# A change to a kernel

A Trainium2 kernel in raw Bass. Each change is traced through the code before it is run; then its result is given, and at the end why.

## The inputs

From the reference program:

~~~python
kernel_name = 'mk_flamingo_gated_d2_seqx_r8_4b876e'
~~~

The reference program's inputs, by name, type and shape:

~~~text
x: float32 [16, 128, 128]
ctx_1024: float32 [16, 77, 128]
g_xattn: float32 [2]
g_ffn: float32 [2]
L0_xattn_W: float32 [128, 128]
L0_xattn_b: float32 [128]
L0_ffn_input_ids: int32 [2, 64]
L0_ffn_gate_w: float32 [16, 128]
L0_ffn_gate_b: float32 [16]
L0_ffn_w13: float32 [16, 128, 128]
L0_ffn_w2: float32 [16, 128, 64]
L0_ffn_w13_s: float32 [128, 128]
L0_ffn_w2_s: float32 [128, 64]
L1_xattn_Wq: float32 [128, 128]
L1_xattn_bq: float32 [128]
L1_xattn_Wk: float32 [128, 128]
L1_xattn_bk: float32 [128]
L1_xattn_Wv: float32 [128, 128]
L1_xattn_bv: float32 [128]
L1_xattn_Wo: float32 [128, 128]
L1_xattn_bo: float32 [128]
L1_ffn_router_w: float32 [8, 128]
L1_ffn_up_proj: float32 [8, 128, 256]
L1_ffn_down_proj: float32 [8, 128, 128]
~~~

## The kernel

This version passes the check below. Parts that the changes do not touch are left out, as marked.

~~~python
from contextlib import ExitStack
import concourse.bass as bass
from concourse import mybir
F32 = mybir.dt.float32
F32R = mybir.dt.float32r
ALU = mybir.AluOpType
ACT = mybir.ActivationFunctionType
AX = mybir.AxisListType.X
P = 128
NB = 16
S = 77
GB = 4
NG = NB // GB
GT = GB * P
GS = GB * S
# ... lines 16 to 18 left out
HK = NH * S
NU = 2
UH = NH // NU
UK = UH * S
UD = UH * HD
CU = -(-UK // P)
NC = NU * CU
VW = 3 * HD
EPS = 1e-5
START = 1
# ... lines 29 to 37 left out
def chunk_head(c):
    return c % CU * P // S
def value_pieces():
    out = []
    for h in range(NH):
        k = 0
        while k < S:
            at = h % UH * S + k
            n = min(S - k, P - at % P)
# ... lines 47 to 56 left out
def flamingo(nc, x, ctx, g_xattn, g_ffn, w0, b0, gate_w, gate_b, w13, w2, w13_s, w2_s,
             wq, bq, wk, bk, wv, bv, wo, bo, router_w, up, down, ident, vs_seed, out):
    with ExitStack() as stack:
        at = [16512]
        def sb(name, shape, dt=F32, offset=None):
# ... lines 62 to 64 left out
            if offset is None:
# ... lines 66 to 72 left out
        def sem(name):
            return stack.enter_context(nc.semaphore(name))
        X = sb("X", [P, NB * P])
        xh = sb("xh", [P, 2 * GT], F32R)
        xl = sb("xl", [P, 2 * GT], F32R)
        xf = sb("xf", [P, GT], F32, place["xl"])
        KS = sb("KS", [P, NB * HK], F32R)
        wraw = sb("wraw", [P, 4, P], F32, place["KS"])
        w13raw = sb("w13raw", [P, 17 * P], F32, place["KS"] + 16 * P)
        w2raw = sb("w2raw", [P, NB * 64 + 128], F32, place["KS"] + 16 * P + 4 * 17 * P)
        VS = sb("VS", [P, NB, NC * VW])
# ... lines 84 to 88 left out
        sg = sb("sg", [P, 2, GT])
        hb = sb("hb", [P, 2, GT])
        hs = sb("hs", [64, GT])
        PX = sb("PX", [P, 2, HK], F32, place["sg"])
        kr = sb("kr", [P, NHG, NB * S])
        QS = sb("QS", [P, NHG * GT], F32R, place["kr"])
        VX = sb("VX", [P, 2 * NC * P + 320], F32, place["kr"] + 4 * NHG * GT)
        CN = sb("CN", [P, NB, P])
        upraw = sb("upraw", [P, 8 * 2 * P], F32, place["CN"])
        cT = sb("cT", [P, NB * S])
        downw = sb("downw", [P, 8, P], F32, place["cT"])
        MT = sb("MT", [P, NB * S + 48])
        pt = sb("pt", [P, NC * P], F32, place["MT"])
        Vn = sb("Vn", [P, NB, P])
        bctx = sb("bctx", [1, NB * S])
        ct = sb("ct", [P, GT], F32R, place["bctx"])
        selB = sb("selB", [P, 16, 64], F32R, place["Vn"])
        selD = sb("selD", [16, 8], F32R)
        ql = sb("ql", [P, GT], F32R, place["ct"])
        RK = sb("RK", [P, NHG, 6, 32], F32R)
        RQ = sb("RQ", [P, NHG, 5, 32], F32R, None)
        I = sb("I", [P, P])
        xn = sb("xn", [P, GT])
# ... lines 112 to 115 left out
        graw = sb("graw", [24, P])
# ... lines 117 to 121 left out
        PA = sb("PA", [P, GS], F32, place["sg"] + 3 * 1280)
        ptA = sb("ptA", [S, GT], F32, place["sg"] + 4 * 1280)
        qf = sb("qf", [P, GT], F32, place["W2T"])
        qh = sb("qh", [P, GT], F32R, place["W2T"] + 4 * GT)
# ... lines 126 to 128 left out
        bvr = sb("bvr", [P, P])
        tgbo = sb("tgbo", [P, P])
        gbr = sb("gbr", [P, 16])
        mask4 = sb("mask4", [P, HG])
        ones = sb("ones", [1, P])
        cols = sb("cols", [P, 4])
        tg = sb("tg", [P, 4])
# ... lines 136 to 141 left out
        asum = sb("asum", [P, 3, GB])
        cmx = sb("cmx", [P, NHG, HG])
        lgT = sb("lgT", [16, GT], F32, place["bctx"] + 4 * GT)
# ... lines 145 to 153 left out
        rsm = sb("rsm", [P, 2, GB])
        comb = sb("comb", [P, GB, 16])
        CH = sb("CH", [P, GB, 32], F32R)
        assert at[0] <= 229344, at[0]
        bank = [psum(f"bank{i}") for i in range(5)]
        Ybank = psum("Ybank", (P, 2 * 512))
        Tb = psum("Tb")
# ... lines 161 to 168 stand in the diff
        d_set = sem("d_set")
        tg_rdy = sem("tg_rdy")
        su_mm, su_a, su_d = map(sem, ("su_mm", "su_a", "su_d"))
        stats, aggr, var_rdy, rstd_rdy, xn_rdy, xnT, xh_rdy, xl_rdy, x_done = map(sem, (
            "stats", "aggr", "var_rdy", "rstd_rdy", "xn_rdy", "xnT", "xh_rdy", "xl_rdy", "x_done"))
        a_sc, a_max, a_exp, a_ptr, a_ptc, a_sum, a_rec, a_r, a_pv = map(sem, (
            "a_sc", "a_max", "a_exp", "a_ptr", "a_ptc", "a_sum", "a_rec", "a_r", "a_pv"))
        v_mm, v_done, k_mm, k_f, k_h, k_l, rk_mm, kr_done, ks_done = map(sem, (
            "v_mm", "v_done", "k_mm", "k_f", "k_h", "k_l", "rk_mm", "kr_done", "ks_done"))
        route = {n: sem("route_" + n) for n in (
            "mm", "act", "lgT", "exp", "mx", "sub", "score", "vals", "top", "keep", "rep", "msk", "w", "sum", "rec",
            "comb", "hi", "lo", "tr", "rdy")}
        q_mm, q_f, q_h, q_l, qs_mm, qs_done, bo_add = map(sem, (
            "q_mm", "q_f", "q_h", "q_l", "qs_mm", "qs_done", "bo_add"))
        c_sc, c_mx, c_sub, c_exp, c_tr, c_ev, c_pv, c_sum, c_rs, c_norm, c_wo, c_fin = map(sem, (
            "c_sc", "c_mx", "c_sub", "c_exp", "c_tr", "c_ev", "c_pv", "c_sum", "c_rs", "c_norm", "c_wo", "c_fin"))
        vs_zero, vx_rdy, wo_rdy = sem("vs_zero"), sem("vx_rdy"), sem("wo_rdy")
        up_split = sem("up_split")
        stored = sem("stored")
        mB = Moe("B", 1, 16, 4, 8, 1, 2.5, 4, 0, 0)
        mD = Moe("D", 3, 8, 2, 8, 0, 1.0, 8, 8, 4)
        for m in (mB, mD):
            m.g_done, m.u_done = sem(m.name + "_gate"), sem(m.name + "_up")
            m.c_done, m.dn = sem(m.name + "_spread"), sem(m.name + "_down")
            m.s_done, m.t2 = sem(m.name + "_silu"), sem(m.name + "_gated")
            m.h_done = sem(m.name + "_hidden")
            m.us_done, m.ss_done = sem(m.name + "_s_up"), sem(m.name + "_s_silu")
        mB.wh, mB.wl, mB.wd, mB.sel, mB.vals, mB.rep, mB.keep = WBH, WBL, W2T, selB, valsB, repB, keepB
        mD.wh, mD.wl, mD.wd, mD.sel, mD.vals, mD.rep, mD.keep = UPH, UPL, downw, selD, valsD, repD, keepD
        mB.gcol, mB.ucol = (lambda k: k * P), (lambda k: (8 + k) * P)
        mD.gcol, mD.ucol = (lambda k: 2 * k * P), (lambda k: (2 * k + 1) * P)
        mB.gw, mD.gw = 0, 16
        mB.crow, mD.crow = 96, 0
        mB.spread = lambda k: selB[96:P, 2 * k:2 * k + 2, :].rearrange("p e i -> p (e i)")
        mD.spread = lambda k: selD[:, k:k + 1].to_broadcast([16, P])
        mB.tg, mD.tg = 2, 3
        passed = {e: sem(f"passed_{n}") for e, n in (
# ... lines 206 to 209 left out
        def slot(g):
            return (g % 2) * GT
        pieces = value_pieces()
        block = stack.enter_context(nc.Block())
        @block.sync
        def _(sp):
            def load_x(g, signal):
                sp.dma_start(X[:, g * GT:(g + 1) * GT].rearrange("p (b d) -> p b d", b=GB),
                             x[g * GB:(g + 1) * GB].rearrange("b t d -> t b d")).then_inc(signal, 16)
# ... lines 219 to 233 stand in the diff
            sp.wait_ge(vs_zero, 1)
            sp.wait_ge(v_done, NG)
            for h, c, row, key, n in pieces:
                col = c * VW + (h % UH - chunk_head(c)) * HD
                sp.dma_start(VS[row:row + n, :, col:col + HD],
                             Vn[key:key + n, :, h * HD:(h + 1) * HD]).then_inc(in_vs, 16)
            sp.wait_ge(a_pv, START + NG)
            sp.wait_ge(rk_mm, START + NG * NHG)
            sp.dma_start(upraw[:].rearrange("p (e n) -> p e n", e=8),
                         up.rearrange("e k n -> k e n")).then_inc(in_up, 16)
            sp.dma_start(downw[:], down.rearrange("e k n -> k e n")).then_inc(in_up, 16)
            sp.wait_ge(ks_done, NG * NHG * HG)
            for n in range(2):
                sp.dma_start(VX[:, n * NC * P:(n + 1) * NC * P], vs_seed).then_inc(in_seed, 16)
            for g in range(NG):
                sp.wait_ge(x_done, START + mD.x_base + g + 1)
                sp.dma_start(out[g * GB:(g + 1) * GB].rearrange("b t d -> t b d"),
                             X[:, g * GT:(g + 1) * GT].rearrange("p (b d) -> p b d", b=GB)).then_inc(stored, 16)
# ... lines 252 to 259 stand in the diff
            nc.gpsimd.memset(keepB[:], LOW)
            nc.gpsimd.memset(keepD[:], LOW)
# ... lines 262 to 268 stand in the diff
            def spread_keys(g):
                for s in range(NHG):
                    keys = kr[:, s, bass.ds(g * GS, GS)].rearrange("p (b k) -> p b k", b=GB)
                    dst = KS[:, bass.ds(g * (GB * HK), GB * HK)].rearrange(
                        "p (b s h k) -> p b s h k", b=GB, s=NHG, h=HG)[:, :, s]
                    for h in range(HG):
                        nc.gpsimd.tensor_tensor(dst[:, :, h], keys,
# ... lines 276 to 282 stand in the diff
            with pool.Fori(0, NG) as g:
                inv_std(NG + g + 2)
                spread_keys(g)
            def split_up(n):
                part = bass.ds(n * 512, 512)
                nc.gpsimd.tensor_copy(UPH[:, part], upraw[:, part]).then_inc(up_split, 1)
                wait_apart(pool, up_split, 2 * n + 1)
                nc.gpsimd.tensor_tensor(UPL[:, part], upraw[:, part], UPH[:, part].bitcast(F32),
                                        ALU.subtract).then_inc(up_split, 1)
            def add_bo(g):
                wait_apart(pool, xn_rdy, 2 * NG + g + 1)
                xg = X[:, bass.ds(g * GT, GT)].rearrange("p (b d) -> p b d", b=GB)
                nc.gpsimd.tensor_tensor(xg, xg, tgbo[:].unsqueeze(1).to_broadcast([P, GB, P]),
                                        ALU.add).then_inc(bo_add, 1)
            def place_values(n, par, first=False):
                if not first:
                    wait_apart(pool, c_pv, START + n - 1)
                src = VS[:, bass.ds(n, 1), :].rearrange("p a (u j d) -> p (a u) j d", u=NU, j=CU)
                step = 2 * P + 3 * HD
                half = CU * P + UD
                for j in (0, 1):
                    at = par * NC * P + j * P + chunk_head(j) * HD
                    dst = VX[:, at:at + NU * half].rearrange("p (u r) -> p u r", u=NU)[:, :, 0:2 * step]
                    dst = dst.rearrange("p u (i r) -> p u i r", i=2)[:, :, :, 0:VW]
                    nc.gpsimd.tensor_copy(dst, src[:, :, j:j + 3:2, :])
                for u in range(NU):
                    at = par * NC * P + u * half + 4 * P + chunk_head(4) * HD
                    i = nc.gpsimd.tensor_copy(VX[:, at:at + 2 * HD], src[:, u, 4, 0:2 * HD])
                i.then_inc(vx_rdy, 1)
            def c_body(g, nxt, last):
                add_bo(g)
                for t in range(GB):
                    if not (last and t == GB - 1):
                        place_values(GB * g + t + 1, (t + 1) % 2)
                    if t == 0:
                        inv_std(nxt)
# ... lines 319 to 323 left out
            pool.wait_ge(mB.dn, START + NG * mB.H)
            pool.wait_ge(in_up, 32)
            with pool.Fori(0, NG - 1) as g:
                c_body(g, 2 * NG + g + 2, False)
            c_body(NG - 1, 3 * NG + 1, True)
            with pool.Fori(0, NG - 1) as g:
                inv_std(3 * NG + g + 2)
        @block.tensor
        def _(pe):
            mm, tr = nc.tensor.matmul, nc.tensor.transpose
            for s in (rk_mm, a_ptr, a_pv, mB.dn, mD.dn, c_tr, c_pv, c_wo):
                pe.sem_inc(s, START)
            pe.wait_ge(in_id, 16)
            pe.wait_ge(in_ctx, 16)
            for g in range(NG):
# ... lines 339 to 354 stand in the diff
                    pe.wait_ge(su_d, 1)
                if g == 3:
                    pe.wait_ge(su_d, 2)
                mm(bC[g][0:1, 0:GS], cols[:, 0:1], cT[:, g * GS:(g + 1) * GS],
                   start=True, stop=True).then_inc(su_mm, 1)
            pe.wait_ge(in_w13, 16 * 6)
            for n in range(5):
# ... lines 362 to 365 left out
                for j in range(4 * n, min(17, 4 * n + 4)):
                    i = tr(bank[n][:, j % 4 * P:j % 4 * P + P], w13raw[:, j * P:(j + 1) * P], I[:])
                i.then_inc(su_mm, 1)
            def norm_T(n):
                pe.wait_ge(xn_rdy, n)
                for t in range(GB):
                    i = tr(Tb[:, t * P:(t + 1) * P], xn[:, t * P:(t + 1) * P], I[:])
# ... lines 373 to 376 left out
            for n in range(3):
                pe.wait_ge(su_a, 11 + n)
                pe.wait_ge(su_d, 7 + n)
                for j in range(4 * n, min(9, 4 * n + 4)):
                    i = tr(bank[n][:, j % 4 * P:j % 4 * P + P], w2raw[:, j * P:(j + 1) * P], I[:])
                i.then_inc(su_mm, 1)
            for g in range(NG):
# ... lines 384 to 386 left out
                for t in range(GB):
                    b = g * GB + t
                    i = mm(bVn[g][0:S, t * P:(t + 1) * P], cT[:, b * S:(b + 1) * S], WX[:, 1, :], start=True, stop=True)
                i.then_inc(v_mm, 1)
            bT, bK, bO, bV = bank[1], bank[2], bank[4], (bank[0], bank[3])
            def a_scores(g):
# ... lines 393 to 395 left out
                for t in range(GB):
                    i = mm(Ybank[:, bass.ds(slot(g) + t * S, S)], xf[:, t * P:(t + 1) * P],
                           MT[:, bass.ds(g * GS + t * S, S)], start=False, stop=t == GB - 1, skip_group_check=True)
                i.then_inc(a_sc, 1)
            def a_keys(g):
                mm(bK[:, 0:GS], WX[:, 0, :], cT[:, bass.ds(g * GS, GS)], start=True, stop=True).then_inc(k_mm, 1)
            def a_repeat(g):
                pe.wait_ge(k_l, g + 1)
                for s in range(NHG):
                    pe.wait_ge(kr_done, START + NHG * g + max(0, s - 1))
                    mm(bV[s % 2][:, 0:GS], RK[:, s, 2:6, :].rearrange("p a b -> p (a b)"), kh[:], start=True, stop=False)
                    mm(bV[s % 2][:, 0:GS], RK[:, s, 0:4, :].rearrange("p a b -> p (a b)"), kl[:],
                       start=False, stop=True).then_inc(rk_mm, 1)
            def a_probs_T(g):
                pe.wait_ge(a_exp, g + 1)
                pe.wait_ge(a_ptc, START + g)
                for t in range(GB):
                    i = tr(bT[0:S, t * P:(t + 1) * P], PA[:, t * S:(t + 1) * S], I[:])
                i.then_inc(a_ptr, 1)
            def a_mix(g):
                pe.wait_ge(a_ptc, START + g + 1)
                pe.wait_ge(x_done, START + g)
                for t in range(GB):
                    i = mm(bO[:, t * P:(t + 1) * P], ptA[:, t * P:(t + 1) * P],
                           CN[0:S, bass.ds(g * GB + t, 1), :].rearrange("p a d -> p (a d)"), start=True, stop=True)
                i.then_inc(a_pv, 1)
            pe.wait_ge(built, 1)
            pe.wait_ge(d_set, 1)
            pe.wait_ge(v_done, NG)
            pe.wait_ge(su_a, 18)
# ... lines 426 to 443 stand in the diff
                i.then_inc(inc, 1)
            def m_up(m, g, k, ring=True):
                if ring:
                    pe.wait_ge(m.t2, m.units * g + k - 1)
                if k == 0:
                    pe.wait_ge(xl_rdy, m.lo_base + g + 1)
                split3(Gb[k % 2][:], (m.wh, m.wl), m.gcol(k), slot(g), m.g_done)
# ... lines 451 to 456 left out
            def m_down(m, g, k):
                wait_apart(pe, m.h_done, START + m.H * g + k + 1)
                if k == 0:
                    pe.wait_ge(x_done, START + m.x_base + g - 1)
# ... lines 461 to 466 left out
            def m_logits(m, g):
                pe.wait_ge(xl_rdy, m.lo_base + g + 1)
                for n, (wp, xp) in enumerate(((GWH, xh), (GWH, xl), (GWL, xh))):
                    i = mm(Tb[0:m.E, :], wp[:, m.gw:m.gw + m.E], xp[:, bass.ds(slot(g), GT)], start=n == 0, stop=n == 2)
                i.then_inc(route["mm"], 1)
            def m_logits_T(m, g):
                wait_apart(pe, route["act"], m.route_base + g + 1)
                for t in range(GB):
                    i = tr(Tb[:, t * m.E:(t + 1) * m.E], lgT[0:m.E, t * P:(t + 1) * P], I[0:m.E, 0:m.E])
                i.then_inc(route["lgT"], 1)
            def m_route_T(m, g):
                pe.wait_ge(route["lo"], m.route_base + g + 1)
                for t in range(GB):
                    i = tr(Tb[0:2 * m.E, t * P:(t + 1) * P], CH[:, t, 0:2 * m.E].bitcast(F32), I[:])
                i.then_inc(route["tr"], 1)
            def m_body(m, g, nxt):
                more = nxt is not None and nxt[1] is m
                m_spread(m, g, 0)
                for k in range(m.units):
                    if k + 2 < m.units:
                        m_up(m, g, k + 2)
                    elif more:
# ... lines 489 to 495 left out
                    if nxt is not None and k == 1:
                        norm_T(nxt[0])
                    if nxt is not None and nxt[1] is not None and k == 3:
                        m_logits(nxt[1], nxt[2])
                    if nxt is not None and nxt[1] is not None and k == 4:
                        m_logits_T(nxt[1], nxt[2])
                    if nxt is not None and nxt[1] is not None and k == m.units - 2:
# ... lines 503 to 514 stand in the diff
                m_body(m, g, (NG + g + 2, m, g + 1))
            m_body(m, NG - 1, (2 * NG + 1, None, 0))
            bS3 = [bank[0], bank[1], bank[2], bank[0]]
            bR = bank[3]
            bP = [bank[4], Ybank[:, 0:GT], bank[4]]
            bOut = Ybank[:, GT:2 * GT]
            def c_query(g):
                pe.wait_ge(xl_rdy, NG + g + 1)
                for n, (wp, xp) in enumerate(((WQH, xh), (WQH, xl), (WQL, xh))):
                    i = mm(Tb[:], wp[:], xp[:, bass.ds(slot(g), GT)], start=n == 0, stop=n == 2)
# ... lines 525 to 532 left out
            def c_scores(g, t, s):
# ... lines 534 to 540 left out
                q = QS[:, s * GT + t * P:s * GT + (t + 1) * P]
                mm(bS3[s][:, 0:HG * S], q, KS[:, bass.ds(n * HK + s * HG * S, HG * S)],
                   start=True, stop=True).then_inc(c_sc, 1)
            need = [2, 4, 4]
            def c_transpose(g, t, r):
# ... lines 546 to 548 left out
                for c in range(4 * r, min(NC, 4 * r + 4)):
                    w = chunk_rows(c)
                    i = tr(bP[r][0:w, c % 4 * P:c % 4 * P + P], PX[:, t % 2, chunk_col(c):chunk_col(c) + w], I[:])
# ... lines 552 to 570 left out
            def c_body(g, first, last):
                for t in range(GB):
# ... lines 573 to 595 left out
                    if t == 1:
                        if not last:
                            c_query(g + 1)
                        else:
                            m_logits(mD, 0)
                    if t == 2 and last:
                        m_logits_T(mD, 0)
# ... lines 603 to 607 left out
            pe.wait_ge(x_done, START + 2 * NG)
            pe.wait_ge(mB.h_done, START + NG * mB.H)
# ... lines 610 to 612 left out
            with pe.Fori(1, NG - 1) as g:
# ... lines 614 to 622 left out
            m_up(m, 0, 1, ring=False)
            with pe.Fori(0, NG - 1) as g:
                m_body(m, g, (3 * NG + g + 2, m, g + 1))
            m_body(m, NG - 1, None)
        @block.scalar
        def _(act):
            A = nc.scalar.activation
# ... lines 630 to 648 stand in the diff
            act.wait_ge(su_mm, 5)
            A(WQH[:], bank[4][:, 0:P], ACT.Copy).then_inc(su_a, 1)
            A(WX[:].rearrange("p a d -> p (a d)"), bank[4][:, P:4 * P], ACT.Copy).then_inc(su_a, 1)
            for g in range(NG):
                act.wait_ge(su_mm, 7 + g)
                A(MT[:, g * GS:(g + 1) * GS], bank[g][:, 0:GS], ACT.Copy).then_inc(su_a, 1)
            act.wait_ge(in_small, 16 * 5)
            A(tg[:], tg[:], ACT.Tanh).then_inc(tg_rdy, 1)
            act.wait_ge(in_col, 32)
            A(cols[:, 1:2], cols[:, 1:2], ACT.Copy, scale=QSCALE).then_inc(tg_rdy, 1)
            for n in range(5):
                act.wait_ge(su_mm, 15 + n)
                w = (min(17, 4 * n + 4) - 4 * n) * P
                A(WBH[:, 4 * n * P:4 * n * P + w], bank[n][:, 0:w], ACT.Copy).then_inc(su_a, 1)
            act.wait_ge(xnT, 1)
            A(xf[:], Tb[:], ACT.Copy).then_inc(xh_rdy, 1)
            for n in range(3):
                act.wait_ge(su_mm, 20 + n)
                w = min(9, 4 * n + 4) - 4 * n
                A(W2T[:, 4 * n:4 * n + w, :].rearrange("p a d -> p (a d)"), bank[n][:, 0:w * P],
                  ACT.Copy).then_inc(su_a, 1)
            def norm_hi(n, dst):
# ... lines 671 to 700 stand in the diff
                A(sg[:, k % 2, :], Gb[k % 2][:], ACT.Silu).then_inc(m.s_done, 1)
            def m_route_act(m, g):
                act.wait_ge(route["mm"], m.route_base + g + 1)
                if m is mB:
                    A(lgT[0:m.E, :], Tb[0:m.E, :], ACT.Tanh, scale=0.5).then_inc(route["act"], 1)
                else:
                    A(lgT[0:m.E, :], Tb[0:m.E, :], ACT.Copy).then_inc(route["act"], 1)
            def m_route_exp(m, g):
                if m is mD:
                    act.wait_ge(route["sub"], g + 1)
                    A(score[:, :, 0:8], lgt[:, :, 0:8], ACT.Exp).then_inc(route["exp"], 1)
            def m_route_copy(m, g):
                act.wait_ge(route["tr"], m.route_base + g + 1)
                A(ct[m.crow:m.crow + 2 * m.E, :], Tb[0:2 * m.E, :], ACT.Copy).then_inc(route["rdy"], 1)
            def m_body(m, g, nxt):
                for k in range(m.units):
                    m_silu(m, g, k)
                    if nxt is not None and k == 2:
                        norm_hi(nxt[0], xh[:, bass.ds(slot(nxt[2]), GT)])
                    if nxt is not None and nxt[1] is not None and k == 4:
                        m_route_act(nxt[1], nxt[2])
                    if nxt is not None and nxt[1] is not None and k == 5:
                        m_route_exp(nxt[1], nxt[2])
                if m.shared:
                    act.wait_ge(m.us_done, g + 1)
                    act.wait_ge(m.dn, START + m.H * g)
# ... lines 727 to 734 stand in the diff
            m_body(m, NG - 1, (2 * NG + 1, None, 0))
            def c_query(g):
                act.wait_ge(q_mm, g + 1)
                act.wait_ge(q_l, g)
                A(qf[:], Tb[:], ACT.Identity, bias=cols[:, 1:2], scale=QSCALE).then_inc(q_f, 1)
            def c_repeat(g, s):
                act.wait_ge(qs_mm, NHG * g + s + 1)
                A(QS[:, s * GT:(s + 1) * GT], Tb[:], ACT.Copy).then_inc(qs_done, 1)
            bSa = [bank[0], bank[1], bank[2], bank[0]]
            def c_exps(g, t, s, first=False):
                n = GB * g + t
                p = PX[:, t % 2, s * HG * S:(s + 1) * HG * S]
                if s in BIAS_EXP:
# ... lines 748 to 750 left out
                    for h in range(HG):
                        i = A(p[:, h * S:(h + 1) * S], bSa[s][:, h * S:(h + 1) * S], ACT.Exp,
                              bias=cmx[:, s, h:h + 1])
                else:
                    act.wait_ge(c_sub, 2 * n + SUB_EXP.index(s) + 1)
                    i = A(p, p, ACT.Exp)
                i.then_inc(c_exp, 1)
            bPa = [bank[4], Ybank[:, 0:GT], bank[4]]
            def c_copy(g, t, r):
# ... lines 760 to 763 left out
                A(pt[:, 4 * r * P:4 * r * P + w], bPa[r][:, 0:w], ACT.Copy).then_inc(c_ev, 1)
            def c_sums(g, t):
# ... lines 766 to 768 left out
                A(sumT[0:UD, :], Ybank[UD:P, GT:GT + P], ACT.Copy)
                A(sumT[UD:P, :], Ybank[0:UD, GT + P:GT + 2 * P], ACT.Copy).then_inc(c_sum, 1)
            def c_body(g, first, last):
                for t in range(GB):
# ... lines 773 to 777 left out
                    if t == 1:
                        norm_hi(2 * NG + 2 + g, xh[:, bass.ds(slot(g + 1), GT)])
# ... lines 780 to 788 left out
                    if t == 1 and last:
                        m_route_act(mD, 0)
# ... lines 791 to 799 left out
            with act.Fori(1, NG - 1) as g:
# ... lines 801 to 805 left out
            with act.Fori(0, NG - 1) as g:
# ... lines 807 to 809 left out
        def _(dve):
            V = nc.vector
            for s in (x_done, mB.h_done, mD.h_done, c_norm, c_fin, c_rs):
                dve.sem_inc(s, START)
            dve.wait_ge(in_id, 16)
            dve.wait_ge(built, 1)
            heads = I[:].rearrange("p (s r) -> p s r", s=NHG)
# ... lines 817 to 820 left out
            V.tensor_reduce(mask4[:], I[:].rearrange("p (t h d) -> p h t d", t=4, h=HG), mybir.AxisListType.XY,
                            ALU.add).then_inc(d_set, 1)
            def xt(g, t):
                return X[:, bass.ds(g * GT + t * P, P)]
            def norm_stats(n, g):
# ... lines 826 to 833 left out
                V.tensor_scalar(ve[:], mv[:, :, 1], EPS, None, ALU.add).then_inc(var_rdy, 1)
# ... lines 835 to 839 left out
                    i = V.tensor_scalar(xn[:, t * P:(t + 1) * P], xt(g, t), mv[:, t, 0:1], rstd[:, t:t + 1],
                                        ALU.subtract, ALU.mult)
                i.then_inc(xn_rdy, 1)
            def norm_lo(n, g):
                dve.wait_ge(xh_rdy, n)
                V.tensor_tensor(xl[:, bass.ds(slot(g), GT)], Tb[:], xh[:, bass.ds(slot(g), GT)].bitcast(F32),
                                ALU.subtract).then_inc(xl_rdy, 1)
# ... lines 847 to 852 stand in the diff
            V.tensor_copy(GWH[:], Tb[:, 0:24]).then_inc(gw_hi, 1)
            dve.wait_ge(gw_hi, 1)
            V.tensor_tensor(GWL[:], Tb[:, 0:24], GWH[:].bitcast(F32), ALU.subtract).then_inc(su_d, 1)
            for g in range(NG):
                dve.wait_ge(su_mm, 11 + g)
                V.tensor_copy(bctx[0:1, g * GS:(g + 1) * GS], bC[g][0:1, 0:GS]).then_inc(su_d, 1)
            for n in range(5):
# ... lines 860 to 862 left out
                V.tensor_tensor(WBL[:, c:c + w], bank[n][:, 0:w], WBH[:, c:c + w].bitcast(F32),
                                ALU.subtract).then_inc(su_d, 1)
            dve.wait_ge(in_x, 16 * (NG - 1))
            norm_stats(2, 1)
            norm_apply(2, 1)
            dve.wait_ge(in_small, 16 * 5)
            for g in range(NG):
                dve.wait_ge(v_mm, g + 1)
                V.tensor_tensor(Vn[0:S, g * GB:(g + 1) * GB, :], bVn[g][0:S, :].rearrange("p (b d) -> p b d", b=GB),
                                bvr[0:S, :].unsqueeze(1).to_broadcast([S, GB, P]), ALU.add).then_inc(v_done, 1)
# ... lines 873 to 909 stand in the diff
                    dve.wait_ge(route["lgT"], n)
                    V.tensor_scalar(score[:], Tb[:, 0:GB * 16].rearrange("p (t e) -> p t e", t=GB), 0.5, 0.5, ALU.mult, ALU.add).then_inc(route["score"], 1)
                    dve.wait_ge(route["score"], n)
                    V.tensor_tensor(m.vals[:, :, 0:m.E], score[:], gbr[:].unsqueeze(1).to_broadcast([P, GB, 16]),
                                    ALU.add).then_inc(route["vals"], 1)
                else:
                    dve.wait_ge(route["exp"], g + 1)
                    V.tensor_copy(m.vals[:, :, 0:m.E], score[:, :, 0:8]).then_inc(route["vals"], 1)
            def route_sub(g):
                dve.wait_ge(route["lgT"], mD.route_base + g + 1)
                lg = Tb[:, 0:GB * 8].rearrange("p (t e) -> p t e", t=GB)
                V.reduce_max(rsm[:, 0, :], lg, AX).then_inc(route["mx"], 1)
                dve.wait_ge(route["mx"], g + 1)
                V.tensor_tensor(lgt[:, :, 0:8], lg, rsm[:, 0, :].unsqueeze(2).to_broadcast([P, GB, 8]),
                                ALU.subtract).then_inc(route["sub"], 1)
            def route_pick(m, g):
                n = m.route_base + g + 1
                wait_apart(dve, route["vals"], n)
                for t in range(GB):
                    i = V.max(top[:, t, :], m.vals[:, t, :])
                i.then_inc(route["top"], 1)
                dve.wait_ge(route["top"], n)
                V.tensor_copy(m.keep[:, :, 0:m.K], top[:, :, 0:m.K]).then_inc(route["keep"], 1)
                wait_apart(dve, route["keep"], n)
                for t in range(GB):
                    i = V.match_replace(m.rep[:, t, :], m.keep[:, t, :], m.vals[:, t, :], GONE)
                i.then_inc(route["rep"], 1)
            def route_weights(m, g):
                n = m.route_base + g + 1
                E = m.E
                dve.wait_ge(route["rep"], n)
                V.tensor_tensor(comb[:, :, 0:E], m.rep[:, :, 0:E], m.vals[:, :, 0:E], ALU.is_lt).then_inc(route["msk"], 1)
                dve.wait_ge(route["msk"], n)
                V.tensor_tensor(comb[:, :, 0:E], comb[:, :, 0:E], score[:, :, 0:E], ALU.mult).then_inc(route["w"], 1)
                dve.wait_ge(route["w"], n)
                V.reduce_sum(rsm[:, 0, :], comb[:, :, 0:E], AX).then_inc(route["sum"], 1)
                dve.wait_ge(route["sum"], n)
                V.reciprocal(rsm[:, 1, :], rsm[:, 0, :]).then_inc(route["rec"], 1)
                dve.wait_ge(route["rec"], n)
                V.scalar_tensor_tensor(out=comb[:, :, 0:E], in0=comb[:, :, 0:E], scalar=m.scale,
                                       in1=rsm[:, 1, :].unsqueeze(2).to_broadcast([P, GB, E]),
                                       op0=ALU.mult, op1=ALU.mult).then_inc(route["comb"], 1)
                dve.wait_ge(route["comb"], n)
                V.tensor_copy(CH[:, :, 0:E], comb[:, :, 0:E]).then_inc(route["hi"], 1)
                dve.wait_ge(route["hi"], n)
                V.tensor_tensor(CH[:, :, E:2 * E], comb[:, :, 0:E], CH[:, :, 0:E].bitcast(F32),
                                ALU.subtract).then_inc(route["lo"], 1)
# ... lines 957 to 964 left out
            def m_body(m, g, nxt):
                for k in range(m.units):
                    m_hidden(m, g, k)
                    if nxt is None:
                        continue
                    n, nm, ng = nxt
# ... lines 971 to 974 left out
                    if k == 2:
                        norm_lo(n, ng)
                    if nm is mD and k == 4:
                        route_sub(ng)
                    if nm is not None and k == 5:
                        route_vals(nm, ng)
                        route_pick(nm, ng)
                        route_weights(nm, ng)
                if m.shared:
                    dve.wait_ge(m.ss_done, g + 1)
                    V.tensor_tensor(hs[:], hs[:], Cb[0:64, :], ALU.mult).then_inc(m.h_done, 1)
                dve.wait_ge(m.dn, START + m.H * g + m.H)
                for t in range(GB):
# ... lines 988 to 997 stand in the diff
            def c_split(g):
                dve.wait_ge(q_f, g + 1)
                dve.wait_ge(qs_mm, NHG * g)
                V.tensor_copy(qh[:], qf[:]).then_inc(q_h, 1)
                dve.wait_ge(q_h, g + 1)
                V.tensor_tensor(ql[:], qf[:], qh[:].bitcast(F32), ALU.subtract).then_inc(q_l, 1)
            bSd = [bank[0], bank[1], bank[2], bank[0]]
            def c_max(g, t, s):
                n = GB * g + t
                dve.wait_ge(c_sc, NHG * n + s + 1)
                V.tensor_reduce(cmx[:, s, :], bSd[s][:, 0:HG * S].rearrange("p (h k) -> p h k", h=HG), AX, ALU.max,
                                negate=True).then_inc(c_mx, 1)
            def c_center(g, t, s, first=False):
# ... lines 1011 to 1014 left out
                V.tensor_tensor(PX[:, t % 2, s * HG * S:(s + 1) * HG * S].rearrange("p (h k) -> p h k", h=HG),
                                bSd[s][:, 0:HG * S].rearrange("p (h k) -> p h k", h=HG),
                                cmx[:, s, :].unsqueeze(2).to_broadcast([P, HG, S]), ALU.add).then_inc(c_sub, 1)
            def c_reciprocal(g, t):
                n = GB * g + t
                dve.wait_ge(c_sum, n + 1)
                V.reciprocal(recT[:], sumT[:]).then_inc(c_rs, 1)
            def c_normalize(g, t):
# ... lines 1023 to 1025 left out
                V.tensor_tensor(OTs[0:UD, :], Ybank[0:UD, GT:GT + P], recT[0:UD, :], ALU.mult)
                V.tensor_tensor(OTs[UD:P, :], Ybank[UD:P, GT + P:GT + 2 * P], recT[UD:P, :],
                                ALU.mult).then_inc(c_norm, 1)
            def c_final(g, t):
# ... lines 1030 to 1033 left out
                V.tensor_tensor(xt(g, t), bank[3][:, 0:P], xt(g, t), ALU.add).then_inc(c_fin, 1)
            def c_body(g, first, last):
                nxt = 0 if last else g + 1
                for t in range(GB):
# ... lines 1038 to 1054 left out
                    if t == 0:
                        norm_stats(2 * NG + 2 + g, nxt)
                    if t == 1:
                        norm_lo(2 * NG + 2 + g, g + 1)
                    if ahead:
                        c_max(*n1, 3)
                    if t == 0:
                        norm_apply(2 * NG + 2 + g, nxt)
                    if t == 1 and not last:
                        c_split(g + 1)
                    if t == 2 and last:
                        route_sub(0)
                        route_vals(mD, 0)
                        route_pick(mD, 0)
                        route_weights(mD, 0)
# ... lines 1070 to 1075 left out
            with dve.Fori(1, NG - 1) as g:
# ... lines 1077 to 1082 left out
            with dve.Fori(0, NG - 1) as g:
                m_body(m, g, (3 * NG + g + 2, m, g + 1))
            m_body(m, NG - 1, None)
_INS = ['x', 'ctx_1024', 'g_xattn', 'g_ffn', 'L0_xattn_W', 'L0_xattn_b', 'L0_ffn_gate_w', 'L0_ffn_gate_b',
# ... lines 1087 to 1109 left out
~~~

## The check

Each version is built for the chip and then run in the instruction-level simulator with its race detector on. The run must end, and the outputs must be finite and agree with the reference within bounds. A version can fail by a data race, a semaphore race, a deadlock, NaN or inf, wrong values, a read of memory that it has not written, or a refusal by the build. The simulator fills memory that was never written with NaN and refuses most reads of bytes that still belong to an earlier tile.

## Change 1, to the kernel above

~~~diff
--- before.py
+++ after.py
@@ -161,8 +161,8 @@
         bC = [Ybank[:, 0:GT], Ybank[:, GT:2 * GT], bank[4], Tb]
         bVn = [Ybank[:, 0:GT], Ybank[:, GT:2 * GT], bank[3], bank[4]]
         Gb, Ub, Cb = bank[0:2], bank[2:4], bank[4]
-        in_id, in_ctx, in_x0, in_x, in_small, in_w, in_w0, in_col = map(sem, (
-            "in_id", "in_ctx", "in_x0", "in_x", "in_small", "in_w", "in_w0", "in_col"))
+        in_id, in_ctx, in_x0, in_x, in_small, in_w, in_w0, in_b0, in_gw, in_col = map(sem, (
+            "in_id", "in_ctx", "in_x0", "in_x", "in_small", "in_w", "in_w0", "in_b0", "in_gw", "in_col"))
         gw_hi, sel_rdy = sem("gw_hi"), sem("sel_rdy")
         in_w13, in_w2, in_up, in_seed, in_vs = map(sem, ("in_w13", "in_w2", "in_up", "in_seed", "in_vs"))
         built = sem("built")
@@ -219,15 +219,20 @@
             sp.dma_start(I[:], ident).then_inc(in_id, 16)
             sp.dma_start(CN[0:S, :, :], ctx.rearrange("b s d -> s b d")).then_inc(in_ctx, 16)
             load_x(0, in_x0)
-            load_x(1, in_x)
             raw = w13raw[:, 0:16 * P].rearrange("p (u j d) -> p u j d", u=2, j=8)
             for e in range(2):
-                src = w13[e::2, 64:P, :].rearrange("j i d -> i j d")
-                sp.dma_start(raw[64 * e:64 * e + 64, 1], src).then_inc(in_w13, 16)
+                for u in range(2):
+                    src = w13[e::2, 64 * u:64 * u + 64, :].rearrange("j i d -> i j d")
+                    sp.dma_start(raw[64 * e:64 * e + 64, u], src).then_inc(in_w13, 16)
+            sp.dma_start(w13raw[0:64, 16 * P:17 * P], w13_s[64:P, :]).then_inc(in_w13, 16)
+            sp.dma_start(w13raw[64:P, 16 * P:17 * P], w13_s[0:64, :]).then_inc(in_w13, 16)
+            load_x(1, in_x)
             sp.dma_start(w2raw[:, 0:NB * 64].rearrange("p (e i) -> p e i", e=16),
                          w2.rearrange("e d i -> d e i")).then_inc(in_w2, 16)
             for n in range(2):
                 sp.dma_start(w2raw[:, NB * 64 + 64 * n:NB * 64 + 64 * n + 64], w2_s).then_inc(in_w2, 16)
+            sp.dma_start(cols[:, 1:2], bq.unsqueeze(1)).then_inc(in_col, 16)
+            sp.dma_start(cols[:, 2:3], bk.unsqueeze(1)).then_inc(in_col, 16)
             load_x(2, in_x)
             load_x(3, in_x)
             sp.wait_ge(vs_zero, 1)
@@ -252,8 +257,6 @@
             sp.wait_ge(stored, 16 * NG)
         @block.gpsimd
         def _(pool):
-            for dst, src in ((tg[:, 0:2], g_xattn), (tg[:, 2:4], g_ffn), (bvr[:], bv), (tgbo[:], bo), (gbr[:], gate_b)):
-                pool.dma_start(dst, src.partition_broadcast(P)).then_inc(in_small, 16)
             nc.gpsimd.memset(mhalf[:], -0.5)
             nc.gpsimd.memset(valsB[:], LOW)
             nc.gpsimd.memset(valsD[:], LOW)
@@ -262,7 +265,11 @@
             nc.gpsimd.memset(RK[:].bitcast(F32), 0.0)
             nc.gpsimd.memset(RQ[:].bitcast(F32), 0.0)
             nc.gpsimd.memset(ones[:], 1.0).then_inc(built, 1)
-            nc.gpsimd.memset(VS[:], 0.0).then_inc(vs_zero, 1)
+            pool.dma_start(graw[0:16, :], gate_w).then_inc(in_gw, 16)
+            pool.dma_start(graw[16:24, :], router_w).then_inc(in_gw, 16)
+            pool.dma_start(cols[:, 0:1], b0.unsqueeze(1)).then_inc(in_b0, 16)
+            for dst, src in ((tg[:, 0:2], g_xattn), (tg[:, 2:4], g_ffn)):
+                pool.dma_start(dst, src.partition_broadcast(P)).then_inc(in_small, 16)
             def inv_std(n):
                 pool.wait_ge(var_rdy, n)
                 nc.gpsimd.tensor_tensor(rstd[:], ve[:], mhalf[:], ALU.pow).then_inc(rstd_rdy, 1)
@@ -276,7 +283,11 @@
                                                 mask4[:, h:h + 1].unsqueeze(2).to_broadcast([P, GB, S]),
                                                 ALU.mult).then_inc(ks_done, 1)
             pool.wait_ge(built, 1)
-            with pool.Fori(0, NG + 1) as g:
+            inv_std(1)
+            for dst, src in ((bvr[:], bv), (tgbo[:], bo), (gbr[:], gate_b)):
+                pool.dma_start(dst, src.partition_broadcast(P)).then_inc(in_small, 16)
+            nc.gpsimd.memset(VS[:], 0.0).then_inc(vs_zero, 1)
+            with pool.Fori(1, NG + 1) as g:
                 inv_std(g + 1)
             pool.wait_ge(d_set, 1)
             pool.wait_ge(kr_done, START + NG * NHG)
@@ -339,16 +350,18 @@
                 for b in range(GB):
                     i = tr(bank[g][:, b * S:(b + 1) * S], CN[0:S, g * GB + b, :], I[0:S, 0:S])
                 i.then_inc(su_mm, 1)
-            pe.wait_ge(in_w, 16 * 6)
+            pe.wait_ge(in_w, 16 * 4)
             for n in range(4):
                 i = tr(bank[4][:, n * P:(n + 1) * P], wraw[:, n, :], I[:])
             i.then_inc(su_mm, 1)
+            pe.wait_ge(in_gw, 32)
             i = tr(Tb[:, 0:24], graw[:], I[0:24, 0:24])
             i.then_inc(su_mm, 1)
-            pe.wait_ge(in_w0, 32)
+            pe.wait_ge(in_w0, 16)
             for g in range(NG):
                 pe.wait_ge(su_a, g + 1)
                 mm(bank[g][:, 0:GS], W0[:], cT[:, g * GS:(g + 1) * GS], start=True, stop=True).then_inc(su_mm, 1)
+            pe.wait_ge(in_b0, 16)
             for g in range(NG):
                 if g == 2:
                     pe.wait_ge(su_a, 6)
@@ -426,18 +439,14 @@
             a_scores(0)
             norm_T(2)
             def a_body(g, scores, norm):
+                a_probs_T(g)
                 a_keys(g)
                 if scores:
                     a_scores(g + 1)
-                a_probs_T(g)
+                a_mix(g)
+                a_repeat(g)
                 if norm:
                     norm_T(g + 3)
-                a_repeat(g)
-                a_mix(g)
-            with pe.Fori(0, NG - 2) as g:
-                a_body(g, True, True)
-            a_body(NG - 2, True, True)
-            a_body(NG - 1, False, False)
             def split3(dst, w, col, xs, inc):
                 for n, (wp, xp) in enumerate(((w[0], xh), (w[0], xl), (w[1], xh))):
                     i = mm(dst, wp[:, col:col + P], xp[:, bass.ds(xs, GT)], start=n == 0, stop=n == 2)
@@ -503,12 +512,19 @@
                         m_route_T(nxt[1], nxt[2])
                 if m.shared:
                     m_down(m, g, m.units)
+            with pe.Fori(0, NG - 2) as g:
+                a_body(g, True, True)
+            a_body(NG - 2, True, True)
+            pe.wait_ge(sel_rdy, 1)
+            a_probs_T(NG - 1)
+            a_keys(NG - 1)
+            m_logits(mB, 0)
+            a_mix(NG - 1)
+            m_logits_T(mB, 0)
+            a_repeat(NG - 1)
             m = mB
             pe.wait_ge(kr_done, START + NG * NHG)
-            pe.wait_ge(sel_rdy, 1)
-            m_logits(m, 0)
             m_up(m, 0, 0, ring=False)
-            m_logits_T(m, 0)
             m_up(m, 0, 1, ring=False)
             m_route_T(m, 0)
             with pe.Fori(0, NG - 1) as g:
@@ -630,19 +646,8 @@
             for s in (kr_done, a_ptc, c_ev):
                 act.sem_inc(s, START)
             act.dma_start(W0[:], w0).then_inc(in_w0, 16)
-            act.dma_start(cols[:, 0:1], b0.unsqueeze(1)).then_inc(in_w0, 16)
             for n, w in enumerate((wq, wk, wv, wo)):
                 act.dma_start(wraw[:, n, :], w).then_inc(in_w, 16)
-            act.dma_start(graw[0:16, :], gate_w).then_inc(in_w, 16)
-            act.dma_start(graw[16:24, :], router_w).then_inc(in_w, 16)
-            raw = w13raw[:, 0:16 * P].rearrange("p (u j d) -> p u j d", u=2, j=8)
-            for e in range(2):
-                src = w13[e::2, 0:64, :].rearrange("j i d -> i j d")
-                act.dma_start(raw[64 * e:64 * e + 64, 0], src).then_inc(in_w13, 16)
-            act.dma_start(w13raw[0:64, 16 * P:17 * P], w13_s[64:P, :]).then_inc(in_w13, 16)
-            act.dma_start(w13raw[64:P, 16 * P:17 * P], w13_s[0:64, :]).then_inc(in_w13, 16)
-            act.dma_start(cols[:, 1:2], bq.unsqueeze(1)).then_inc(in_col, 16)
-            act.dma_start(cols[:, 2:3], bk.unsqueeze(1)).then_inc(in_col, 16)
             for g in range(NG):
                 act.wait_ge(su_mm, g + 1)
                 A(cT[:, g * GS:(g + 1) * GS], bank[g][:, 0:GS], ACT.Copy).then_inc(su_a, 1)
@@ -671,30 +676,31 @@
                 act.wait_ge(xnT, n)
                 A(dst, Tb[:], ACT.Copy).then_inc(xh_rdy, 1)
             norm_hi(2, xf[:])
-            def a_body(g, nxt):
+            def a_exps(g):
                 act.wait_ge(a_max, g + 1)
                 act.wait_ge(a_ptr, START + g)
                 for t in range(GB):
                     i = A(PA[:, t * S:(t + 1) * S], Ybank[:, bass.ds(slot(g) + t * S, S)], ACT.Exp,
                           bias=amax[:, t:t + 1])
                 i.then_inc(a_exp, 1)
+            def a_body(g, nxt, more):
+                act.wait_ge(a_ptr, START + g + 1)
+                act.wait_ge(a_pv, START + g)
+                A(ptA[:], bank[1][0:S, :], ACT.Copy).then_inc(a_ptc, 1)
                 act.wait_ge(k_mm, g + 1)
                 A(kf[:], bank[2][:, 0:GS], ACT.Identity, bias=cols[:, 2:3]).then_inc(k_f, 1)
                 act.wait_ge(k_f, g + 1)
                 act.wait_ge(rk_mm, START + NHG * g)
                 A(kh[:], kf[:], ACT.Copy).then_inc(k_h, 1)
-                act.wait_ge(a_ptr, START + g + 1)
-                act.wait_ge(a_pv, START + g)
-                A(ptA[:], bank[1][0:S, :], ACT.Copy).then_inc(a_ptc, 1)
-                if nxt is not None:
-                    norm_hi(g + 3, nxt)
+                if not more:
+                    m_route_act(mB, 0)
                 for s in range(NHG):
                     act.wait_ge(rk_mm, START + NHG * g + s + 1)
                     A(kr[:, s, bass.ds(g * GS, GS)], bank[3 * (s % 2)][:, 0:GS], ACT.Copy).then_inc(kr_done, 1)
-            with act.Fori(0, NG - 2) as g:
-                a_body(g, xf[:])
-            a_body(NG - 2, xh[:, 0:GT])
-            a_body(NG - 1, None)
+                    if s == 1 and more:
+                        a_exps(g + 1)
+                if nxt is not None:
+                    norm_hi(g + 3, nxt)
             def m_silu(m, g, k):
                 act.wait_ge(m.g_done, m.units * g + k + 1)
                 act.wait_ge(m.h_done, START + m.H * g + max(0, k - 1))
@@ -727,8 +733,12 @@
                     A(hs[:], Cb[64:P, :], ACT.Silu).then_inc(m.ss_done, 1)
                 if nxt is not None and nxt[1] is not None:
                     m_route_copy(nxt[1], nxt[2])
+            a_exps(0)
+            with act.Fori(0, NG - 2) as g:
+                a_body(g, xf[:], True)
+            a_body(NG - 2, xh[:, 0:GT], True)
+            a_body(NG - 1, None, False)
             m = mB
-            m_route_act(m, 0)
             m_route_copy(m, 0)
             with act.Fori(0, NG - 1) as g:
                 m_body(m, g, (NG + g + 2, m, g + 1))
@@ -847,6 +857,9 @@
             dve.wait_ge(in_x0, 16)
             norm_stats(1, 0)
             norm_apply(1, 0, first=True)
+            V.tensor_tensor(selD[:], I[0:16, 0:8], I[0:16, 8:16], ALU.add)
+            V.tensor_tensor(selB[96:P], I[96:P, 96:112].unsqueeze(2).to_broadcast([32, 16, 64]),
+                            I[96:P, 112:P].unsqueeze(2).to_broadcast([32, 16, 64]), ALU.add).then_inc(sel_rdy, 1)
             dve.wait_ge(su_a, 6)
             V.tensor_tensor(WQL[:], bank[4][:, 0:P], WQH[:].bitcast(F32), ALU.subtract).then_inc(su_d, 1)
             dve.wait_ge(su_mm, 6)
@@ -873,37 +886,35 @@
             dve.wait_ge(tg_rdy, 1)
             V.tensor_scalar(WX[:, 2, :], WX[:, 2, :], tg[:, 1:2], None, ALU.mult).then_inc(wo_rdy, 1)
             V.tensor_scalar(tgbo[:], tgbo[:], tg[:, 1:2], None, ALU.mult).then_inc(d_set, 1)
-            V.tensor_tensor(selD[:], I[0:16, 0:8], I[0:16, 8:16], ALU.add)
-            V.tensor_tensor(selB[96:P], I[96:P, 96:112].unsqueeze(2).to_broadcast([32, 16, 64]),
-                            I[96:P, 112:P].unsqueeze(2).to_broadcast([32, 16, 64]), ALU.add).then_inc(sel_rdy, 1)
-            def a_body(g, nxt):
+            def a_maxima(g):
                 dve.wait_ge(a_sc, g + 1)
                 sc = Ybank[:, bass.ds(slot(g), GS)].rearrange("p (t k) -> p t k", t=GB)
                 V.tensor_reduce(amax[:], sc, AX, ALU.max, negate=True).then_inc(a_max, 1)
+            def a_body(g, nxt, more):
                 if nxt is not None:
                     norm_stats(g + 3, nxt)
+                dve.wait_ge(a_exp, g + 1)
+                V.reduce_sum(asum[:, 0, :], PA[:].rearrange("p (t k) -> p t k", t=GB), AX).then_inc(a_sum, 1)
+                if more:
+                    a_maxima(g + 1)
                 dve.wait_ge(k_h, g + 1)
                 V.tensor_tensor(kl[:], kf[:], kh[:].bitcast(F32), ALU.subtract).then_inc(k_l, 1)
+                dve.wait_ge(a_sum, g + 1)
+                V.reciprocal(asum[:, 1, :], asum[:, 0, :]).then_inc(a_rec, 1)
                 if nxt is not None:
                     norm_apply(g + 3, nxt)
-                dve.wait_ge(a_exp, g + 1)
-                V.reduce_sum(asum[:, 0, :], PA[:].rearrange("p (t k) -> p t k", t=GB), AX).then_inc(a_sum, 1)
-                dve.wait_ge(a_sum, g + 1)
-                V.reciprocal(asum[:, 1, :], asum[:, 0, :]).then_inc(a_rec, 1)
                 dve.wait_ge(a_rec, g + 1)
                 V.tensor_scalar(asum[:, 2, :], asum[:, 1, :], tg[:, 0:1], None, ALU.mult).then_inc(a_r, 1)
+                if not more:
+                    route_vals(mB, 0)
+                    route_pick(mB, 0)
+                    route_weights(mB, 0)
                 dve.wait_ge(a_r, g + 1)
                 dve.wait_ge(a_pv, START + g + 1)
                 for t in range(GB):
                     i = V.scalar_tensor_tensor(out=xt(g, t), in0=bank[4][:, t * P:(t + 1) * P],
                                                scalar=asum[:, 2, t:t + 1], in1=xt(g, t), op0=ALU.mult, op1=ALU.add)
                 i.then_inc(x_done, 1)
-            with dve.Fori(0, NG - 2) as g:
-                a_body(g, g + 2)
-            dve.wait_ge(x_done, START + 1)
-            a_body(NG - 2, 0)
-            norm_lo(NG + 1, 0)
-            a_body(NG - 1, None)
             def route_vals(m, g):
                 n = m.route_base + g + 1
                 if m is mB:
@@ -988,10 +999,14 @@
                     i = V.scalar_tensor_tensor(out=xt(g, t), in0=Ybank[:, bass.ds(slot(g) + t * P, P)],
                                                scalar=tg[:, m.tg:m.tg + 1], in1=xt(g, t), op0=ALU.mult, op1=ALU.add)
                 i.then_inc(x_done, 1)
+            a_maxima(0)
+            with dve.Fori(0, NG - 2) as g:
+                a_body(g, g + 2, True)
+            dve.wait_ge(x_done, START + 1)
+            a_body(NG - 2, 0, True)
+            norm_lo(NG + 1, 0)
+            a_body(NG - 1, None, False)
             m = mB
-            route_vals(m, 0)
-            route_pick(m, 0)
-            route_weights(m, 0)
             with dve.Fori(0, NG - 1) as g:
                 m_body(m, g, (NG + g + 2, m, g + 1))
             m_body(m, NG - 1, (2 * NG + 1, None, 0))
~~~

### Trace

1. Hunks in order.
- Semaphores: `in_b0` and `in_gw` are added.
- sync queue: six `in_w13` loads, `load_x(1)` moved later, two `in_col` loads.
- gpsimd: `graw` (`in_gw`), `cols[:, 0:1]` (`in_b0`) and five `in_small` loads regrouped; `inv_std(1)` pulled in front of the `VS` memset; loop now `Fori(1, NG + 1)`.
- tensor setup: waits `in_w` 64, `in_gw` 32, `in_w0` 16, `in_b0` 16.
- tensor attention body: order becomes probs_T, keys, scores(g+1), mix, repeat, norm_T. The last trip is unrolled with `m_logits(mB, 0)` and `m_logits_T(mB, 0)` inside. Banks 0 to 4, `Ybank`, `Tb`.
- scalar: loads removed; `a_exps(g + 1)` inside the `kr` loop; `m_route_act(mB, 0)` in the last trip.
- vector: `selD`/`selB` earlier; `a_maxima(g + 1)` early; routing of mB group 0 placed before the last `X` update, which reads bank[4].

2. DMA counts. `in_w` gets 4 increments of 16 from `enumerate((wq, wk, wv, wo))`, wait 64. `in_gw` gets 32, wait 32. `in_w0` and `in_b0` get 16 each. `in_w13` gets 2×2+2 = 6 loads, wait 96. `in_col` gets 32, and `in_small` gets 2+3 = 5 loads, wait 80. Each wait needs its full total, so partial completions of DMAs sharing a semaphore cannot satisfy it. `cols[:, 0:1]` is first read after `pe.wait_ge(in_b0, 16)`, and `graw` after `pe.wait_ge(in_gw, 32)`. Closed.

3. gpsimd order. Does `inv_std(1)` before the last `in_small` loads form a cycle? It waits `var_rdy` 1, which comes from `norm_stats(1, 0)` after `in_id`, `built` and `in_x0`. `built` is signalled earlier on gpsimd. The vector wait on `in_small` comes only after `norm_apply(2, 1)`, which needs `inv_std(2)`; that follows a memset with no wait. The loop g = 1..4 gives n = 2..5, so with n = 1 the set 1..5 is complete. No cycle.

4. `selB` lies on `Vn`. It writes partitions 96 to 127, while `Vn[0:S]` holds partitions 0 to 76, so the early write touches none of the values. Its input `I` is covered by `dve.wait_ge(in_id, 16)`, and both tensor inputs start at partition 96. `sel_rdy` is waited on before the unrolled last trip. Closed.

5. First trip, g = 0. Vector `a_maxima(0)` waits `a_sc` 1 from `a_scores(0)`. Scalar `a_exps(0)` waits `a_max` 1. Tensor `a_probs_T(0)` waits `a_exp` 1, then keys(0) and `a_scores(1)` into the other Ybank bank. Vector sums PA, takes `a_maxima(1)`, then computes `kl` after `k_h` 1, so `k_l` 1 releases `a_repeat(0)`. Scalar copies `kr` for s = 0 and 1, then runs `a_exps(1)` on `a_max` 2. For s = 3 the tensor engine needs `kr_done` START+2, which those two copies supply. No cycle.

6. Can `a_exps(g + 1)` overwrite PA while it is read? The transpose read is covered by `a_ptr` START+g+1. The vector `reduce_sum` precedes `a_maxima(g + 1)` on the vector queue, which the Trainium skill states to be strict FIFO, and `a_exps(g + 1)` waits for that `a_max`. `amax` is rewritten only after `dve.wait_ge(a_exp, g + 1)`. Closed.

7. Other reuse, middle trip g = 1. `kf` is rewritten after `k_mm` 3 in trip 2; that matmul follows `a_repeat(1)`, which waited `k_l` 2. `kh` waits `rk_mm` START+NHG·g, and `kl` follows through `k_h`. bT waits `a_ptc`; `ptA` waits `a_pv`; `a_mix(g)` waits `x_done` START+g before overwriting bank[4]. xf is rewritten after `norm_T(g + 3)`, which follows `a_scores(g + 1)`. The waits on xf inside `a_scores` are left out. All printed chains close.

8. Last trip, deadlock. `m_logits(mB, 0)` waits `xl_rdy` 1 from `norm_lo(NG + 1, 0)`, which needs `xh_rdy` 5, hence `norm_T(5)` at the end of tensor trip 2. `norm_apply(5, 0)` comes before the X update there. Scalar then runs ptA(3), kf, kh and `m_route_act`. Vector gives `k_l` 4 before routing, so `a_repeat(3)` is free. `m_logits_T` needs only `route["act"]` 1. Everything progresses.

9. `lgT` is at bctx + 2048 bytes, and bctx row 0 spans 4928 bytes, so `lgT` covers part of the bias for later groups. `lgT` is written after `route["mm"]` 1, which follows `a_scores(3)` in tensor order, and matmuls complete in program order. `ct[96:128]` does not share bctx's partition. Closed.

10. What guarded the hand-over of bank[4] to the expert phase? `bO` is bank[4] and `Cb` is bank[4]. The last trip's vector code reads it: `in0=bank[4][:, t * P:(t + 1) * P]`, then `x_done` reaches START+4. Before the change, `route_vals`, `route_pick` and `route_weights` for mB group 0 followed that update on the vector queue. `route["lo"]` 1 therefore implied that the bank had been read.

11. Now `if not more: route_vals... route_weights` precedes `dve.wait_ge(a_r, g + 1)` and the four bank[4] reads. `route["lo"]` 1 no longer says anything about those reads. The tensor engine runs `m_up(0, 0)`, `m_up(0, 1)`, `m_route_T(m, 0)` (wait `route["lo"]` 1), then `m_body`, whose first call is `m_spread(m, 0, 0)`. Scalar answers `route["tr"]` with `route["rdy"]`; nothing in that chain touches the vector update.

12. Does another wait order it? `kr_done` START+16 comes from scalar. `m_up` with `ring=False` skips `t2`. The body of `m_spread` is left out; its target should be `Cb`, the bank that `hs[:]` and the hidden products read. An `x_done` wait of START+4 there would make the printed `m_down` wait redundant: `pe.wait_ge(x_done, START + m.x_base + g - 1)` is START+3 for g = 0 if `x_base` is 4, and comes later in tensor order. That START+3 is only the update of group 2. A wait on `h_done` for the first expert's finished hidden product would close a cycle, because the vector engine needs the spread first. Nothing printed orders the spread write after the four reads.

13. Timing does not separate them either. Right after `route["lo"]` the vector engine begins four reads of bank[4], while the tensor engine transposes four small blocks, scalar copies 512 columns, and the spread begins. The Trainium skill calls a TensorE write and a VectorE access to one bank and quadrant at once a collision.

14. Remaining banks. `m_up` writes bank[0] and bank[3] after `kr_done`, bank[2] after `k_l` 4, and bank[1] after `a_ptc` START+4. `sg[:, 1]` overlaps PA, but `m_silu` follows `m_route_copy`, which follows the vector sum. Those close.

15. Weighing. Counts, deadlock and buffer reuse hold. The fault found is bank[4]: the spread of mB group 0 against the last attention update, unordered since routing moved ahead of that update. The hidden lines of `m_spread` leave some doubt, but the looser `m_down` wait suggests they hold no guard. A data race on PSUM is forecast.

Verdict before the run: it fails with a data race (chance of passing: 27 in 100).

### Result

The version failed with a data race.

~~~text
PsumBankConflict: PSUM bank conflict (core 0): PE WRITE(bank4) and the earlier DVE READ(bank4) both use PSUM bank 4, partitions 0-31, and nothing orders them: the earlier instruction is DVE instruction #145 and engine PE is only synchronized with DVE instructions through #141.
Prior Instruction I-3665 : DVE TensorScalarPtr out=[dt.float32@X_49_set+1920:[[2048, 128], [1, 128]]] in=[dt.float32@bank4_set+384:[[512, 128], [1, 128]], dt.float32@asum_116_set+11:[[12, 128], [1, 1]], dt.float32@X_49_set+1920:[[2048, 128], [1, 128]]] op0=AluOpType.mult reverse0=False op1=AluOpType.add reverse1=False apply_transpose=False is_tensor_scalar_addr=False is_scalar_tensor_tensor=True is_tensor_tensor_scan=False negate_second_output=False  update:S[x_done]++1
Current Instruction I-966 :  PE Matmult wait:S[route_rdy]>=R[PE_tmp_963] out=[dt.float32@bank4_set:[[512, 128], [1, 512]]] in=[dt.float32r@ct_78_set+49152:[[512, 32], [1, 512]], dt.float32r@selB_79_set+98304:[[1024, 32], [1, 128]]] start_tensor_calc=True stop_tensor_calc=True tile_size=(32, 128) tile_position=(96, 0)  update:S[B_spread]++1
~~~

## Trying a fix

Steps 10 to 12 found this: the spread (I-966) overwrites bank4 while the group 3 `X` update (I-3665, DVE #145) may still read it. PE's knowledge of DVE ends at #141. PE must wait for `x_done` START + NG before `m_body`, keeping the routing early.

~~~diff
--- before.py
+++ after.py
@@ -528,4 +528,5 @@
             m_up(m, 0, 1, ring=False)
             m_route_T(m, 0)
+            pe.wait_ge(x_done, START + NG)
             with pe.Fori(0, NG - 1) as g:
                 m_body(m, g, (NG + g + 2, m, g + 1))
~~~

The fourth attention update raises `x_done` to START + NG after its four bank4 reads, so the spread then follows all of them. That update needs only `a_pv` and `a_r` besides the routing, all supplied earlier in PE order, so no cycle forms. The next `x_done` increment needs `mB.dn`, hence comes after this wait. A second fault behind this one, in left-out lines, remains the main risk. Chance of passing: 85 in 100.

The patched version passed the check.

The run confirms that the race is gone with the early routing kept; the patched version was not run on a chip. The patch cures the fault: the spread waits for the last attention update of `X` and gives up only its overlap with it. By the printed code, a scalar wait for the same `x_done` count before the first `m_route_copy` would order the spread too, since the spread waits for that copy's `route["rdy"]`; that version was not run. The forecast's "all supplied earlier in PE order" is false of `a_r`, which the vector engine raises itself.

## Why change 1 failed

Two engines' uses of one PSUM bank in the same 32-partition quadrant must be ordered, directly or through a chain of waits, and the message reports a pair that nothing orders. Before the change, the mB routing for group 0 followed the last attention update on the vector queue, so its final increment also covered the bank's reads.

A chip can be harmed: the Trainium skill says a TensorE write and a VectorE read in one bank and quadrant at once raise an error and return wrong data, and an early spread would also overwrite the unread attention output. Not run on a chip.

The trace in hindsight. The forecast of a data race was right. Steps 10 to 12 decided it, and they hold.

Step 12 rested on the left-out body of `m_spread`, on a guessed `x_base` of 4 and on a guess about an `h_done` wait. The result settles that the spread writes bank4 with no sufficient guard. Step 7 left the xf waits inside `a_scores` open; the patched version passes with those lines untouched.

To carry over. When independent work is moved ahead of the last use of a bank or buffer on one engine's queue, check whether a semaphore of the moved work was what told another engine that the memory was free.
